# A change to a kernel

A Trainium2 kernel in raw Bass. Each change is traced through the code before it is run; then its result is given, and at the end why.

## The inputs

From the reference program:

~~~python
kernel_name = 'mk_early_fusion_d1_tok_img512_r4_20bc75'
~~~

The reference program's inputs, by name, type and shape:

~~~text
x: float32 [128, 3, 224, 224]
txt: float32 [128, 77, 128]
L0_tok_W: float32 [128, 2352]
L0_tok_b: float32 [128]
L0_tok_class_token: float32 [1, 128]
L0_tok_pos_embed: float32 [65, 128]
L0_attn_Wq: float32 [128, 128]
L0_attn_Wk: float32 [128, 128]
L0_attn_Wv: float32 [128, 128]
L0_attn_Wr: float32 [128, 128]
L0_attn_alpha: float32 [128]
L0_attn_beta: float32 [128]
L0_ffn_Wq: float32 [1024, 128]
L0_ffn_bq: float32 [1024]
L0_ffn_keys: float32 [8, 2, 128, 64]
L0_ffn_w_down_embed: float32 [16384, 128]
L0_ffn_w_up_embed: float32 [16384, 128]
~~~

## The kernel

This version passes the check below. Parts that the changes do not touch are left out, as marked.

~~~python
from contextlib import ExitStack
import concourse.bass as bass
from concourse import mybir
F32 = mybir.dt.float32
U32 = mybir.dt.uint32
ALU = mybir.AluOpType
ACT = mybir.ActivationFunctionType
AX = mybir.AxisListType
P = 128
D = 128
GRID, PATCH, CH = 8, 28, 3
IMG = GRID * PATCH
# ... lines 13 to 15 left out
N_POS = N_IMG_TOK + N_TXT
# ... lines 17 to 28 left out
BANK = 512
HEADS, TOPK, EXP = 8, 8, 128
PAIRS = [(0, 1, 8), (1, 1, 4), (2, 2, 2), (4, 4, 1)]
N_CAND = sum(ni * nj for _, ni, nj in PAIRS)
ROW = 2 * D
GELU_C = 0.7978845608028654
GELU_K = 0.044715
def group_size(g):
    return N_POS - GRP * g if isinstance(g, int) and g == N_GRP - 1 else GRP
def run_skewed(eng, count, stages):
    deepest = max(lag for lag, _ in stages)
    def step(s, parity_of_step, pair):
        for lag, fn in stages:
            if isinstance(s, int):
                if 0 <= s - lag < count:
                    fn(s - lag, (s - lag) % BUFS, (s - lag) // BUFS)
            else:
                parity = (parity_of_step - lag) % BUFS
                fn(s - lag, parity, pair - (lag + parity - parity_of_step) // BUFS)
    first = -(-deepest // BUFS) * BUFS
    last = first + (count - 1 - first) // BUFS * BUFS
    for s in range(first):
        step(s, None, None)
    with eng.Fori(first // BUFS, last // BUFS) as pair:
# ... lines 53 to 58 left out
def wait_at_gate(eng, sem, value, gate):
    eng.wait_ge(sem, value)
    eng.sem_inc(gate, 1)
def new_semaphores(nc, ctx, prefix, names):
    return [ctx.enter_context(nc.semaphore(f"{prefix}_{n}")) for n in names.split()]
# ... lines 64 to 69 left out
def build_embed(nc, m, x, txt, tok_wT, tok_b, cls, pos, attn_w, alpha, beta, wqT, bq, keysT):
    with ExitStack() as ctx:
# ... lines 72 to 90 left out
        acc = m.ps[:, 0:2, :]
        tp = m.ps[0:KC, 2:2 + 2 * T_RING, :]
# ... lines 93 to 109 left out
        def _(act):
# ... lines 111 to 118 left out
            for half in range(2):
                act.dma_start(m.keys[64 * half:64 * half + 64, :, EXP * half:EXP * half + EXP],
                              keysT[64 * half:64 * half + 64]).then_inc(weights_in, 16)
            act.sem_inc(act_copied, T_RING)
# ... lines 123 to 131 left out
        def _(pool):
# ... lines 133 to 138 left out
            pool.iota(m.count[:, :], pattern=[[1, EXP]], base=0, channel_multiplier=0,
                      allow_small_or_imprecise_dtypes=True)
        @block.tensor
        def _(pe):
            pe.sem_inc(transposed, X_CREDIT)
            pe.sem_inc(chunk_done, T_RING)
# ... lines 145 to 175 left out
        def _(dve):
            dve.sem_inc(sorted_, X_RING)
            dve.sem_inc(dve_copied, T_RING)
            dve.sem_inc(acc_read, 1)
            dve.wait_ge(const_in, 16 * (N_CONST + 2))
            dve.tensor_tensor(m.h[:, 0, :], clsb, posb[:, 0, :], ALU.mult).then_inc(cls_made, 1)
            with dve.Fori(0, GRID) as gy:
# ... lines 183 to 193 left out
                for b in range(2):
                    at = gy * GRID + (1 + HALF * b)
                    last = dve.tensor_tensor(m.h[:, bass.ds(at, HALF), :], blocks_of(acc[:, b, :], HALF),
                                             posb[:, bass.ds(at, HALF), :], ALU.mult)
                last.then_inc(acc_read, 1)
def reciprocal_deviations(nc, dve, act, m, step, root_done, variances_ready):
# ... lines 200 to 205 left out
    dve.tensor_scalar(t[:, :], var, EPS, None, ALU.add).then_inc(step, 1)
# ... lines 207 to 209 left out
    dve.tensor_tensor(t[:, :], t[:, :], m.rstd[:, :], ALU.mult).then_inc(step, 1)
    dve.wait_ge(step, variances_ready + 3)
    dve.tensor_tensor(t[:, :], t[:, :], m.rstd[:, :], ALU.mult).then_inc(step, 1)
    dve.wait_ge(step, variances_ready + 4)
    dve.tensor_scalar(t[:, :], t[:, :], -0.5, 1.5, ALU.mult, ALU.add).then_inc(step, 1)
    dve.wait_ge(step, variances_ready + 5)
    dve.tensor_tensor(m.rstd[:, :], m.rstd[:, :], t[:, :], ALU.mult).then_inc(step, 1)
    dve.wait_ge(step, variances_ready + 6)
def group_statistics(dve, m, at, n, step, before, gate):
    dve.sem_inc(gate, 1)
    for j in range(n):
        last = dve.bn_stats(m.bn6[:, j, :], m.h[:, at + j, :])
# ... lines 222 to 224 left out
        last = dve.bn_aggr(m.bn2[:, j, :], m.bn6[:, j, :])
# ... lines 226 to 228 left out
def build_statistics(nc, m):
    with ExitStack() as ctx:
# ... lines 231 to 233 left out
        def _(dve):
            dve.tensor_scalar(m.alphab[:, :], m.alphab[:, :], SCALE, None, ALU.mult)
            dve.tensor_scalar(m.betab[:, :], m.betab[:, :], SCALE, None, ALU.mult)
# ... lines 237 to 260 left out
def softmax_stages(nc, m, b, sems, r_bank, total):
# ... lines 262 to 271 left out
    def divide(pool):
        def fn(g, p, pair):
# ... lines 274 to 276 left out
            pool.tensor_tensor(w, w, bcast_last(b.rec[p][:, 0:n], D), ALU.mult).then_inc(divided, 1)
        return fn
    def sum_up(pe):
        def fn(g, p, pair):
            n = group_size(g)
            pe.wait_ge(divided, g + 1)
            pe.matmul(total[:, 0:n * D], m.ident[:, :], b.w[p][:, 0:n * D], start=isinstance(g, int) and g == 0,
                      stop=isinstance(g, int) and g == N_GRP - 1, skip_group_check=True).then_inc(summed, 1)
        return fn
    return exps, divide, sum_up
def build_query(nc, m):
    b = Softmax(m)
    with ExitStack() as ctx:
# ... lines 290 to 293 left out
        turn = [m.ps[:, p, :] for p in range(BUFS)]
        q = [m.ps[:, 2 + p, :] for p in range(BUFS)]
        total = m.ps[:, 4, :]
# ... lines 297 to 299 left out
        def _(pool):
            def norm(g, p, pair):
# ... lines 302 to 307 left out
                pool.tensor_tensor(x, x, m.rstd[:, bass.ds(at, n)].unsqueeze(2).to_broadcast([P, n, D]),
                                   ALU.mult).then_inc(normed, 1)
            run_skewed(pool, N_GRP, [(0, norm), (2, divide(pool))])
        @block.sync
        def _(sp):
            for p in range(BUFS):
                sp.sem_inc(saved[p], 16)
# ... lines 315 to 322 left out
        def _(act):
            act.sem_inc(copied, BUFS)
            act.sem_inc(exped, BUFS)
# ... lines 326 to 333 left out
        def _(pe):
            pe.sem_inc(turned, BUFS)
            pe.sem_inc(projected, BUFS)
            pe.sem_inc(summed, BUFS)
# ... lines 338 to 352 left out
        def _(dve):
            dve.sem_inc(logits, BUFS)
            dve.sem_inc(weighed, BUFS)
            def logit(g, p, pair):
# ... lines 357 to 360 left out
                dve.tensor_tensor(s, blocks_of(q[p][:, 0:n * D], n), bcast_mid(m.alphab[:, :], n), ALU.mult).then_inc(step, 1)
                dve.wait_ge(step, g + 1)
                dve.tensor_reduce(b.neg_max[p][:, 0:n], s, AX.X, ALU.max, negate=True).then_inc(logits, 1)
            def weigh(g, p, pair):
# ... lines 365 to 370 left out
                dve.tensor_tensor(hg, hg, q_g, ALU.add)
                dve.tensor_tensor(b.w[p][:, 0:n * D], b.e[p][:, 0:n * D], q[p][:, 0:n * D], ALU.mult).then_inc(weighed, 1)
            run_skewed(dve, N_GRP, [(0, logit), (1, weigh)])
            dve.wait_ge(summed, N_GRP + BUFS)
            dve.tensor_reduce(m.gq[:, :], total.rearrange("p (n d) -> p d n", d=D), AX.X, ALU.add).then_inc(done, 1)
def build_key(nc, m):
    b = Softmax(m)
    with ExitStack() as ctx:
# ... lines 379 to 381 left out
        k = [m.ps[:, p, :] for p in range(BUFS)]
        total = m.ps[:, 2, :]
# ... lines 384 to 393 left out
        def _(pe):
            pe.sem_inc(k_ready, BUFS)
            pe.sem_inc(summed, BUFS)
# ... lines 397 to 405 left out
        def _(act):
            act.sem_inc(exped, BUFS)
# ... lines 408 to 412 left out
        def _(dve):
            dve.sem_inc(r_ready, BUFS)
            dve.sem_inc(logits, BUFS)
            dve.sem_inc(weighed, BUFS)
            def logit(g, p, pair):
# ... lines 418 to 422 left out
                dve.tensor_tensor(r, blocks_of(k[p][:, 0:n * D], n), bcast_mid(m.gq[:, :], n), ALU.mult).then_inc(r_ready, 1)
                dve.wait_ge(r_ready, g + 1 + BUFS)
                dve.tensor_tensor(s, r, bcast_mid(m.betab[:, :], n), ALU.mult).then_inc(step, 1)
                dve.wait_ge(step, g + 1)
                dve.tensor_reduce(b.neg_max[p][:, 0:n], s, AX.X, ALU.max, negate=True).then_inc(logits, 1)
            def weigh(g, p, pair):
# ... lines 429 to 432 left out
                dve.tensor_tensor(b.w[p][:, 0:n * D], b.e[p][:, 0:n * D], b.r[p][:, 0:n * D], ALU.mult).then_inc(weighed, 1)
            run_skewed(dve, N_GRP, [(0, logit), (1, weigh)])
            dve.wait_ge(summed, N_GRP + BUFS)
            dve.tensor_reduce(m.gk[:, :], total.rearrange("p (n d) -> p d n", d=D), AX.X, ALU.add).then_inc(done, 1)
def build_value(nc, m, hmid):
    with ExitStack() as ctx:
        (stored, gate, gk_turned, gk_copied, v_ready, kv_ready, o_ready, step, added, root_done) = new_semaphores(
            nc, ctx, "v", "stored gate gk_turned gk_copied v_ready kv_ready o_ready step added root_done")
        v = [m.ps[:, p, :] for p in range(BUFS)]
        out = [m.ps[:, 2 + p, :] for p in range(BUFS)]
        gk_ps = m.ps[:, 4, 0:P]
# ... lines 444 to 455 left out
        def _(pe):
            pe.sem_inc(v_ready, BUFS)
            pe.sem_inc(o_ready, BUFS)
# ... lines 459 to 473 left out
        def _(dve):
            dve.sem_inc(kv_ready, BUFS)
            dve.sem_inc(added, BUFS)
# ... lines 477 to 479 left out
            def times_key(g, p, pair):
# ... lines 481 to 483 left out
                dve.tensor_tensor(blocks_of(kv[p][:, 0:n * D], n), blocks_of(v[p][:, 0:n * D], n),
                                  bcast_mid(gkT, n), ALU.mult).then_inc(kv_ready, 1)
            def add(g, p, pair):
# ... lines 487 to 489 left out
                dve.tensor_tensor(hg, hg, blocks_of(out[p][:, 0:n * D], n), ALU.add).then_inc(added, 1)
                dve.wait_ge(added, g + 1 + BUFS)
                group_statistics(dve, m, g * GRP, n, step, g * 3, gate)
            run_skewed(dve, N_GRP, [(0, times_key), (2, add)])
# ... lines 494 to 497 left out
GATHERED = 3
ROUND_POS = GATHERED + 1
ROUNDS = N_POS // ROUND_POS
TAIL_POS = N_POS - ROUNDS * ROUND_POS
STEPS = GATHERED * HEADS
PREP = dict(norm=0, top_a=2, top_b=3, pairs=4, index=5)
DENSE_PREP = dict(norm=3, top_a=5, top_b=6, pairs=7)
HALF_HEADS = HEADS // 2
CHUNK_BLOCKS = 8
BANK_BLOCKS = BANK // P
CHUNK_RING = 4
TABLE_CHUNKS = EXP // CHUNK_BLOCKS
ROUND_CHUNKS = 2 * TABLE_CHUNKS
S_BANKS = EXP // BANK_BLOCKS
HOT = 4
ITEMS = P // (2 * HOT)
DOWN_AT = {0: 3, 1: 3, 2: 3, 3: 3, 4: 2, 5: 2}
ITEMS_AT = {**dict.fromkeys(range(6, 12), 2), **dict.fromkeys(range(12, 16), 1)}
UP_AT = dict.fromkeys(range(16, 24), 2)
FIRST_ITEM_STEP = min(ITEMS_AT)
def share(table, at):
    before = sum(n for s, n in table.items() if s < at)
    return list(range(before, before + table.get(at, 0)))
assert sum(DOWN_AT.values()) == sum(UP_AT.values()) == TABLE_CHUNKS and sum(ITEMS_AT.values()) == ITEMS
class Window:
    def __init__(self, r, buf, dense=True, first=False, last=False):
        self.r, self.buf, self.dense, self.first = r, buf, dense, first
        self.tile = r * GATHERED + buf
        self.pos = r * ROUND_POS + buf
        self.next_buf = (buf + 1) % GATHERED
        self.next_round = r + 1 if buf == GATHERED - 1 else r
        self.next_pos = self.next_round * ROUND_POS + self.next_buf
        self.prep = r * ROUND_POS + (2 + buf)
# ... lines 531 to 536 stand in the diff
    with eng.Fori(1, ROUNDS - 1) as r:
        for buf in range(GATHERED):
            run(Window(r, buf))
    for buf in range(GATHERED):
        run(Window(ROUNDS - 1, buf, last=True))
    for buf in range(TAIL_POS):
        run(Window(ROUNDS, buf, dense=False))
def build_experts(nc, m, table, down_t, up_t, hmid, out):
    with ExitStack() as ctx:
        (xn_made, x_turned, x_copied, q_made, q_biased, scored, keys_step, picked, weight_in,
         weights_exped, found) = new_semaphores(
            nc, ctx, "p", "xn_made x_turned x_copied q_made q_biased scored keys_step picked weight_in "
            "weights_exped found")
        (dots, gelu_in, tanhed, valued, diag_made, rows_used, gathering, sum_read, dve_gate) = new_semaphores(
            nc, ctx, "g", "dots gelu_in tanhed valued diag_made rows_used gathering sum_read dve_gate")
        rows_in = [ctx.enter_context(nc.semaphore(f"g_rows_in{h}")) for h in range(HEADS)]
        (split_step, split_made, split_turned, coef_made, hot_made, hot_scaled, g_made, v_done, s_made,
         s_taken, up_used, dense_read) = new_semaphores(
            nc, ctx, "d", "split_step split_made split_turned coef_made hot_made hot_scaled g_made v_done s_made "
            "s_taken up_used dense_read")
        chunk_in = [ctx.enter_context(nc.semaphore(f"d_chunk_in{i}")) for i in range(CHUNK_RING)]
        h_in = [ctx.enter_context(nc.semaphore(f"h_in{b}")) for b in range(GATHERED)]
        h_stored = [ctx.enter_context(nc.semaphore(f"h_stored{b}")) for b in range(GATHERED)]
        dense_in, dense_res_in, dense_stored = new_semaphores(nc, ctx, "h", "dense_in dense_res_in dense_stored")
        n_rows, n_v, n_ring = HEADS * TOPK * ROW, EXP * P, CHUNK_RING * CHUNK_BLOCKS * P
        assert n_rows + n_v + n_ring <= BIG
        rows = m.big[:, 0:n_rows].rearrange("p (s r) -> p s r", r=ROW)
        v = m.big[:, n_rows:n_rows + n_v].rearrange("p (b t) -> p b t", t=P)
        ring = m.big[:, n_rows + n_v:n_rows + n_v + n_ring].rearrange(
            "p (c b k) -> p c b k", c=CHUNK_RING, b=CHUNK_BLOCKS)
        o = 0
# ... lines 568 to 573 left out
        xn = [take(D) for _ in range(GATHERED + 1)]
# ... lines 575 to 577 left out
        best = take(2 * HEADS * TOPK)
        best_no = take(2 * HEADS * TOPK, U32)
        cand = take(HEADS * N_CAND)
        cand_expert = take(HEADS * N_CAND)
        top = take(HEADS * TOPK)
        top_no = take(HEADS * TOPK, U32)
        hit = take(HEADS * TOPK * N_CAND)
        expert = take(HEADS * TOPK)
        experts = [take(HEADS * TOPK, U32) for _ in range(GATHERED + 1)]
        wexp = take(HEADS * TOPK)
        wsum = take(HEADS)
        weight = [take(HEADS * TOPK) for _ in range(GATHERED + 1)]
        h_buf = [take(D) for _ in range(GATHERED)]
        dot = take(HEADS * TOPK)
        square = take(TOPK)
        gin = take(2 * TOPK)
        th = take(2 * TOPK)
        half_xw = take(2 * TOPK)
        value = take(2 * TOPK)
        diag = take(2 * TOPK * P)
        dense_h = take(D)
        dense_res = take(D)
        e1_no = take(HEADS * TOPK, U32)
        e2_no = take(HEADS * TOPK, U32)
        split = take(3 * P).rearrange("p (c n k) -> p c n k", c=3, n=2)
        coef = take(3 * P // 2).rearrange("p (c t) -> p c t", c=3)
        hot1 = [take(HOT * EXP) for _ in range(2)]
        hot2 = [take(HOT * EXP) for _ in range(2)]
        hot2w = [take(HOT * EXP) for _ in range(2)]
        x_ps = m.ps[:, 0, 0:P]
# ... lines 608 to 617 stand in the diff
        def _(sp):
            def stream(r):
                for c in range(ROUND_CHUNKS):
                    src = down_t if c < TABLE_CHUNKS else up_t
                    at = c % TABLE_CHUNKS * CHUNK_BLOCKS * P
                    old = c - CHUNK_RING
                    if 0 <= old < TABLE_CHUNKS:
                        sp.wait_ge(s_made, r * S_BANKS + (old + 1) * (CHUNK_BLOCKS // BANK_BLOCKS))
                    else:
                        old = c if old < 0 else old - TABLE_CHUNKS + CHUNK_RING
                        sp.wait_ge(up_used, r * TABLE_CHUNKS + (old + 1))
                    sp.dma_start(ring[:, c % CHUNK_RING].rearrange("p b k -> p (b k)"),
                                 src[:, at:at + CHUNK_BLOCKS * P]).then_inc(chunk_in[c % CHUNK_RING], 16)
            with sp.Fori(0, ROUNDS) as r:
                stream(r)
        @block.gpsimd
        def _(pool):
            def gather(w):
                wait_at_gate(pool, found, w.tile + 1, gathering)
                for head in range(HEADS):
                    wait_at_gate(pool, rows_used, w.tile * HEADS + (head + 1), gathering)
                    for k in range(head * TOPK, (head + 1) * TOPK):
                        pool.indirect_dma_start(out=rows[:, k, :], out_offset=None, in_=table,
                                                in_offset=bass.IndirectOffsetOnAxis(
                                                    ap=experts[w.buf][:, k:k + 1], axis=0)).then_inc(rows_in[head], 16)
            windows(pool, gather)
        @block.scalar
        def _(act):
            def copy_turned(q, to):
                act.wait_ge(x_turned, q + 1)
                nc.scalar.activation(to, x_ps, ACT.Copy).then_inc(x_copied, 1)
            def bias_queries(q, half):
                act.wait_ge(q_made, q * 2 + (half + 1))
                act.wait_ge(scored, q * 2 + (half + 1))
                for i in range(HALF_HEADS):
                    head = half * HALF_HEADS + i
                    last = nc.scalar.activation(qT[:, head * P:(head + 1) * P], q_ps[:, i, :], ACT.Identity,
                                                bias=m.bq[:, head:head + 1])
                last.then_inc(q_biased, 1)
            def exp_weights(q):
                act.wait_ge(weight_in, q + 1)
                nc.scalar.activation(wexp, wexp, ACT.Exp).then_inc(weights_exped, 1)
            def load(b, pos):
                act.dma_start(h_buf[b], hmid[:, pos, :]).then_inc(h_in[b], 16)
            def store_and_load(w, head):
# ... lines 663 to 678 stand in the diff
                if w.buf == 1 and head == 4 and w.dense and not (isinstance(w.r, int) and w.r == ROUNDS - 1):
                    act.wait_ge(xn_made, w.prep)
                    act.dma_start(dense_h, hmid[:, w.pos + (ROUND_POS + GATHERED - 1), :]).then_inc(dense_in, 16)
            def take_scores(w, c):
                for b in range(c * CHUNK_BLOCKS // BANK_BLOCKS, (c + 1) * CHUNK_BLOCKS // BANK_BLOCKS):
                    act.wait_ge(s_made, w.r * S_BANKS + (b + 1))
                    nc.scalar.activation(v[:, b * BANK_BLOCKS:(b + 1) * BANK_BLOCKS, :], work_ps[b % 2][:, :, :],
                                         ACT.Gelu_apprx_tanh).then_inc(s_taken, 1)
            def scale_hot(w, c):
                act.wait_ge(hot_made, w.r * ITEMS + (c + 1))
                for i in range(HOT):
                    t = c * HOT + i
# ... lines 691 to 703 stand in the diff
                                                scale=value[:, i:i + 1])
                last.then_inc(diag_made, 1)
            def run(w):
                for head in range(HEADS):
                    at = w.buf * HEADS + head
                    if w.prep is not None and head == PREP["norm"]:
                        copy_turned(w.prep, xT)
                    if w.dense_prep is not None and head == DENSE_PREP["norm"]:
                        copy_turned(w.dense_prep, dense_xT)
                    down, items = (share(DOWN_AT, at), share(ITEMS_AT, at)) if w.dense else ([], [])
                    for c in down[:1]:
                        take_scores(w, c)
                    if items and items[0] == 0:
                        scale_hot(w, 0)
# ... lines 718 to 724 stand in the diff
                        if c + 1 < ITEMS:
                            scale_hot(w, c + 1)
                    for prep, when in ((w.prep, PREP), (w.dense_prep, DENSE_PREP)):
                        if prep is None:
                            continue
                        if head == when["norm"]:
                            bias_queries(prep, 0)
                        if head == when["norm"] + 1:
                            bias_queries(prep, 1)
                        if head == when["pairs"]:
                            exp_weights(prep)
                    store_and_load(w, head)
            act.sem_inc(diag_made, DIAG_CREDIT)
            act.sem_inc(s_taken, S_CREDIT)
            for b in range(GATHERED):
                load(b, b)
            act.dma_start(dense_h, hmid[:, GATHERED, :]).then_inc(dense_in, 16)
            for q, to in enumerate((xT, dense_xT)):
                copy_turned(q, to)
                bias_queries(q, 0)
# ... lines 745 to 751 stand in the diff
            act.wait_ge(dense_stored, 16 * ROUNDS)
        @block.tensor
        def _(pe):
            pe.sem_inc(scored, 2)
            pe.sem_inc(rows_used, ROWS_CREDIT)
            pe.sem_inc(up_used, CHUNK_RING)
            def turn(q, b):
                pe.wait_ge(xn_made, q + 1)
                pe.transpose(x_ps, xn[b], m.ident[:, :]).then_inc(x_turned, 1)
            def query(q, half, xT_of):
                pe.wait_ge(x_copied, q + 1)
                pe.wait_ge(q_biased, q * 2 + half) if not (isinstance(q, int) and q * 2 + half == 0) else None
                for i in range(HALF_HEADS):
                    head = half * HALF_HEADS + i
                    last = pe.matmul(q_ps[:, i, :], m.wqT[:, head * P:(head + 1) * P], xT_of, start=True, stop=True)
                last.then_inc(q_made, 1)
            def score(q, half):
                pe.wait_ge(q_biased, q * 2 + (half + 1))
                pe.wait_ge(picked, q * 2 + (half + 1))
                for i in range(HALF_HEADS):
                    head = half * HALF_HEADS + i
                    last = pe.matmul(s_ps[:, 2 * i:2 * i + 2, :], qT[:, head * P:(head + 1) * P],
                                     m.keys[:, head, :], start=True, stop=True)
                last.then_inc(scored, 1)
            def dense_down(w, c):
                pe.wait_ge(chunk_in[c % CHUNK_RING], w.r * (16 * ROUND_CHUNKS // CHUNK_RING) + 16 * (c // CHUNK_RING + 1))
                for b in range(CHUNK_BLOCKS):
                    bank, col = divmod(c * CHUNK_BLOCKS + b, BANK_BLOCKS)
                    if col == 0:
                        pe.wait_ge(s_taken, w.r * S_BANKS + (bank + 1))
                    last = pe.matmul(work_ps[bank % 2][:, col, :], ring[:, c % CHUNK_RING, b, :], dense_xT, start=True, stop=True)
                    if col == BANK_BLOCKS - 1:
# ... lines 784 to 801 stand in the diff
                for b in range(CHUNK_BLOCKS):
                    block_no = c * CHUNK_BLOCKS + b
# ... lines 804 to 816 stand in the diff
            def run(w):
                for head in range(HEADS):
                    at = w.buf * HEADS + head
                    preps = [(q, when, b, xt) for q, when, b, xt in (
                        (w.prep, PREP, w.next_buf, xT), (w.dense_prep, DENSE_PREP, GATHERED, dense_xT)) if q is not None]
                    for q, when, b, xt in preps:
                        if head == when["norm"]:
                            turn(q, b)
                        if head == when["norm"] + 1:
                            score(q, 0)
                            query(q, 1, xt)
                    if w.dense:
                        if at == 1:
                            pe.wait_ge(split_made, w.r + 1)
                            for i in range(3):
                                last = pe.transpose(split_ps[:, i, :], split[:, i].rearrange("p n k -> p (n k)"), m.ident[:, :])
                            last.then_inc(split_turned, 1)
                        for c in share(DOWN_AT, at):
                            dense_down(w, c)
                        for c in share(ITEMS_AT, at)[:1]:
# ... lines 837 to 843 stand in the diff
                    for q, when, b, xt in preps:
                        if head == when["norm"]:
                            query(q, 0, xt)
                        if head == when["top_a"]:
                            score(q, 1)
            for q, b, xt in ((0, 0, xT), (1, GATHERED, dense_xT)):
                turn(q, b)
                query(q, 0, xt)
                score(q, 0)
# ... lines 853 to 864 stand in the diff
            def best_keys(q, half):
                wait_at_gate(dve, scored, q * 2 + (half + 3), dve_gate)
                at = half * HALF_HEADS * 2
                for i in range(2 * HALF_HEADS):
                    last = dve.max(best[:, (at + i) * TOPK:(at + i + 1) * TOPK], s_ps[:, i, :])
                last.then_inc(keys_step, 1)
                wait_at_gate(dve, keys_step, q * KEYS_STEPS + (half + 1), dve_gate)
                for i in range(2 * HALF_HEADS):
                    j = slice((at + i) * TOPK, (at + i + 1) * TOPK)
                    last = dve.max_index(best_no[:, j], best[:, j], s_ps[:, i, :])
                last.then_inc(picked, 1)
            def best_pairs(q):
                dve.wait_ge(picked, q * 2 + 3)
                sc = best.rearrange("p (h c r) -> p h c r", c=2, r=TOPK)
                no = best_no.rearrange("p (h c r) -> p h c r", c=2, r=TOPK)
                sums = cand.rearrange("p (h c) -> p h c", c=N_CAND)
                numbers = cand_expert.rearrange("p (h c) -> p h c", c=N_CAND)
                at = 0
                for i0, ni, nj in PAIRS:
                    for i in range(i0, i0 + ni) if nj > 1 else [i0]:
                        w = nj if nj > 1 else ni
                        shape = [P, HEADS, w]
                        rank = slice(i, i + 1) if nj > 1 else slice(i0, i0 + ni)
                        dve.tensor_tensor(sums[:, :, at:at + w], sc[:, :, 0, rank].to_broadcast(shape),
                                          sc[:, :, 1, 0:nj].to_broadcast(shape), ALU.add)
                        last = dve.scalar_tensor_tensor(
                            out=numbers[:, :, at:at + w], in0=no[:, :, 0, rank].to_broadcast(shape), scalar=float(EXP),
                            in1=no[:, :, 1, 0:nj].to_broadcast(shape), op0=ALU.mult, op1=ALU.add)
                        at += w
                last.then_inc(keys_step, 1)
# ... lines 895 to 905 left out
            def expert_numbers(q, b, signal):
# ... lines 907 to 912 left out
                dve.tensor_tensor(by_head, by_head,
                                  cand_expert.rearrange("p (h c) -> p h c", c=N_CAND).unsqueeze(2)
                                  .to_broadcast([P, HEADS, TOPK, N_CAND]), ALU.mult).then_inc(keys_step, 1)
                dve.wait_ge(keys_step, q * KEYS_STEPS + 6)
                dve.tensor_reduce(expert, hits, AX.X, ALU.add).then_inc(keys_step, 1)
                dve.wait_ge(keys_step, q * KEYS_STEPS + 7)
                dve.tensor_copy(experts[b], expert).then_inc(signal, 1)
                dve.wait_ge(weights_exped, q + 1)
                w = wexp.rearrange("p (h r) -> p h r", r=TOPK)
                dve.tensor_reduce(wsum, w, AX.X, ALU.add).then_inc(keys_step, 1)
                dve.wait_ge(keys_step, q * KEYS_STEPS + 8)
                dve.reciprocal(wsum, wsum).then_inc(keys_step, 1)
                dve.wait_ge(keys_step, q * KEYS_STEPS + 9)
                return dve.tensor_tensor(weight[b].rearrange("p (h r) -> p h r", r=TOPK), w, bcast_last(wsum, TOPK), ALU.mult)
            def split_pairs(w):
                expert_numbers(w.dense_q, GATHERED, split_step).then_inc(split_step, 1)
                dve.wait_ge(split_step, w.r * 3 + 2)
                number = experts[GATHERED]
                dve.tensor_scalar(e1_no, number, EXP.bit_length() - 1, None, ALU.logical_shift_right)
                dve.tensor_scalar(e2_no, number, EXP - 1, None, ALU.bitwise_and).then_inc(split_step, 1)
                dve.wait_ge(split_step, w.r * 3 + 3)
                dve.tensor_copy(split[:, 0], bcast_mid(e1_no, 2))
                dve.tensor_copy(split[:, 1], bcast_mid(e2_no, 2))
                dve.tensor_copy(split[:, 2], bcast_mid(weight[GATHERED], 2)).then_inc(split_made, 1)
            def take_coef(w):
                dve.wait_ge(split_turned, w.r + 1)
                for side in range(2):
                    part = slice(P // 2 * side, P // 2 * (side + 1))
                    last = dve.tensor_copy(coef[part], split_ps[part, :, P // 2 * side:P // 2 * (side + 1)])
                last.then_inc(coef_made, 1)
            def make_hot(w, c):
                if c == 0:
                    dve.wait_ge(coef_made, w.r + 1)
                for hot, row in ((hot1, 0), (hot2, 1)):
                    last = dve.tensor_tensor(blocks_of(hot[c % 2], HOT), bcast_mid(m.count[:, :], HOT),
# ... lines 948 to 961 stand in the diff
                weigh_values(w, c)
            def down(w, head):
                x = dot[:, head * TOPK:(head + 1) * TOPK]
                pair = slice((head % 2) * TOPK, (head % 2 + 1) * TOPK)
                dve.wait_ge(rows_in[head], w.tile * (16 * TOPK) + 16 * TOPK)
                for k in range(TOPK):
                    row = rows[:, head * TOPK + k, 0:D]
                    last = dve.tensor_tensor_reduce(row, row, xn[w.buf], 1.0, 0.0, ALU.mult, ALU.add, x[:, k:k + 1])
                last.then_inc(dots, 1)
                dve.wait_ge(dots, w.tile * (2 * HEADS) + (2 * head + 1))
                dve.tensor_tensor(square, x, x, ALU.mult).then_inc(dots, 1)
                dve.scalar_tensor_tensor(out=half_xw[:, pair], in0=x, scalar=0.5,
                                         in1=weight[w.buf][:, head * TOPK:(head + 1) * TOPK], op0=ALU.mult, op1=ALU.mult)
# ... lines 975 to 986 stand in the diff
                    items = share(ITEMS_AT, at) if w.dense else []
                    if w.prep is not None and head == PREP["norm"]:
                        dve.wait_ge(h_in[w.next_buf], w.next_round * 16 + 16)
                        normalise(h_buf[w.next_buf], w.next_pos, w.next_buf)
                    if w.dense_prep is not None and head == DENSE_PREP["norm"]:
                        dve.wait_ge(dense_in, w.r * 16 + 32)
                        normalise(dense_h, w.r * ROUND_POS + (ROUND_POS + GATHERED), GATHERED)
# ... lines 994 to 999 stand in the diff
                    if w.dense and at == 2:
                        take_coef(w)
                    if w.prep is not None:
                        if head == PREP["top_a"]:
                            best_keys(w.prep, 0)
                        if head == PREP["top_b"]:
                            best_keys(w.prep, 1)
                        if head == PREP["pairs"]:
                            best_pairs(w.prep)
                        if head == PREP["index"]:
                            expert_numbers(w.prep, w.next_buf, found)
                    if w.dense_prep is not None:
                        if head == DENSE_PREP["top_a"]:
                            best_keys(w.dense_prep, 0)
                        if head == DENSE_PREP["top_b"]:
                            best_keys(w.dense_prep, 1)
                        if head == DENSE_PREP["pairs"]:
# ... lines 1017 to 1031 stand in the diff
            best_keys(0, 1)
            best_pairs(0)
            expert_numbers(0, 0, found)
            dve.wait_ge(dense_in, 16)
            normalise(dense_h, GATHERED, GATHERED)
            best_keys(1, 0)
# ... lines 1038 to 1043 stand in the diff
          down_t, up_t, out):
    hmid = nc.dram_tensor("hmid", (P, N_POS, D), F32, kind="Internal").ap()
    m = Core()
    with ExitStack() as ctx:
        def sb(name, shape):
            return ctx.enter_context(nc.sbuf_tensor(name, shape, F32))
        m.big = sb("big", [P, BIG])
        m.scratch = sb("scratch", [P, SCRATCH])
        m.h = m.big[:, 0:N_POS * D].rearrange("p (n d) -> p n d", d=D)
        m.work = m.big[:, N_POS * D:2 * N_POS * D]
        top = SCRATCH
        def keep(n):
            nonlocal top
            top -= n
            return m.scratch[:, top:top + n]
        m.attn_w = keep(4 * D).rearrange("p (n d) -> p n d", d=D)
        m.alphab, m.betab, m.gq, m.gk = (keep(D) for _ in range(4))
        m.newton = keep(N_POS)
        m.bn6 = keep(GRP * 6).rearrange("p (n k) -> p n k", k=6)
        m.bn2 = keep(GRP * 2).rearrange("p (n k) -> p n k", k=2)
        m.small = top
        m.ident = sb("ident", [P, P])
        m.wqT = sb("wqT", [P, HEADS * P])
        m.bq = sb("bq", [P, HEADS])
        m.keys = sb("keys", [P, HEADS, 2 * EXP])
        m.count = sb("count", [P, EXP])
        m.stat = sb("stat", [P, N_POS, 2])
        m.rstd = sb("rstd", [P, N_POS])
        m.ps = ctx.enter_context(nc.psum_tensor("ps", [P, 8, BANK], F32))
        build_embed(nc, m, x, txt, tok_wT, tok_b, cls, pos, [wq, wk, wv, wr], alpha, beta, ffn_wqT, ffn_bq, keysT)
        build_statistics(nc, m)
# ... lines 1075 to 1078 left out
def kernel(**inputs):
# ... lines 1080 to 1084 left out
    data = {
# ... lines 1086 to 1092 left out
        "keysT": a["L0_ffn_keys"].transpose(1, 3, 0, 2).reshape(P, HEADS, EXP),
        "table": np.concatenate([down, up], axis=1),
        "down_t": down.reshape(EXP, EXP, D).transpose(2, 1, 0).reshape(D, EXP * EXP),
        "up_t": up.reshape(EXP, EXP * D),
# ... lines 1097 to 1102 left out
    build(nc, *aps.values(), out)
    r = run_bass_kernel_spmd(nc, [{f"in_{k}": v for k, v in data.items()}], core_ids=[0])
    return r.results[0]["out_h"]
~~~

## The check

Each version is built for the chip and then run in the instruction-level simulator with its race detector on. The run must end, and the outputs must be finite and agree with the reference within bounds. A version can fail by a data race, a semaphore race, a deadlock, NaN or inf, wrong values, a read of memory that it has not written, or a refusal by the build. The simulator fills memory that was never written with NaN and refuses most reads of bytes that still belong to an earlier tile.

## Change 1, to the kernel above

~~~diff
--- before.py
+++ after.py
@@ -531,6 +531,13 @@
         self.dense_prep = None if last or not dense or buf < GATHERED - 1 else r * ROUND_POS + (ROUND_POS + 1)
         if not dense:
             self.prep = r * ROUND_POS + (1 + buf) if buf < TAIL_POS - 1 else None
+def earlier(w, head, lag):
+    if w.first and w.buf == 0 and head < lag:
+        return None
+    return w.tile - int(head < lag), (w.buf - int(head < lag)) % GATHERED, (head - lag) % HEADS, w.tile * HEADS + (head - lag)
+def last_step(lag):
+    tile = ROUNDS * GATHERED + TAIL_POS - 1
+    return tile, TAIL_POS - 1, HEADS - 1 - lag, tile * HEADS + HEADS - 1 - lag
 def windows(eng, run):
     for buf in range(GATHERED):
         run(Window(0, buf, first=True))
@@ -608,10 +615,10 @@
         split_ps = m.ps[:, 0, P:4 * P].rearrange("p (c t) -> p c t", c=3)
         q_ps = m.ps[:, 1, :].rearrange("p (h i) -> p h i", i=P)
         s_ps = m.ps[:, 2:4, :].rearrange("p b (h e) -> p (b h) e", e=EXP)
-        up_ps = m.ps[:, 4, 0:D]
+        up_ps = [m.ps[:, 4, b * D:(b + 1) * D] for b in range(GATHERED)]
         dense_ps = m.ps[:, 5, 0:D]
         work_ps = [m.ps[:, 6 + b, :].rearrange("p (n k) -> p n k", k=P) for b in range(2)]
-        S_CREDIT, ROWS_CREDIT, DIAG_CREDIT = 2, HEADS, 2
+        S_CREDIT, ROWS_CREDIT, DIAG_CREDIT, V_CREDIT, SUM_CREDIT = 2, HEADS, 2, 2, GATHERED
         KEYS_STEPS = 9
         block = ctx.enter_context(nc.Block())
         @block.sync
@@ -663,16 +670,16 @@
                 b = (w.buf - 1) % GATHERED
                 r = w.r if w.buf else w.r - 1
                 if not (w.first and w.buf == 0):
-                    if head == 1:
-                        act.wait_ge(sum_read, w.tile + 1)
+                    if head == 4:
+                        act.wait_ge(sum_read, w.tile + SUM_CREDIT)
                         act.dma_start(out[:, w.pos - 1 if w.buf else w.pos - 2, :], h_buf[b]).then_inc(h_stored[b], 16)
-                    if head == 3 and w.dense and not (isinstance(r, int) and r == ROUNDS - 1 and b >= TAIL_POS):
+                    if head == 6 and w.dense and not (isinstance(r, int) and r == ROUNDS - 1 and b >= TAIL_POS):
                         act.wait_ge(h_stored[b], r * 16 + 16)
                         load(b, (r + 1) * ROUND_POS + b)
-                if w.buf == 0 and head == 2 and not w.first:
+                if w.buf == 0 and head == 3 and not w.first:
                     act.wait_ge(dense_read, w.r + 1)
                     act.dma_start(out[:, w.pos - 1, :], dense_res).then_inc(dense_stored, 16)
-                if w.buf == 0 and head == 4 and w.dense:
+                if w.buf == 0 and head == 6 and w.dense:
                     if not w.first:
                         act.wait_ge(dense_stored, w.r * 16)
                     act.dma_start(dense_res, hmid[:, w.pos + GATHERED, :]).then_inc(dense_res_in, 16)
@@ -691,13 +698,15 @@
                     last = nc.scalar.activation(hot2w[c % 2][:, i * EXP:(i + 1) * EXP], hot2[c % 2][:, i * EXP:(i + 1) * EXP],
                                                 ACT.Copy, scale=coef[:, 2, t:t + 1])
                 last.then_inc(hot_scaled, 1)
-            def head_values(w, head):
+            def tanh(w, head):
                 k = head % 2
                 act.wait_ge(gelu_in, w.tile * HEADS + (head + 1))
                 nc.scalar.activation(th[:, k * TOPK:(k + 1) * TOPK], gin[:, k * TOPK:(k + 1) * TOPK], ACT.Tanh,
                                      scale=GELU_C * GELU_K).then_inc(tanhed, 1)
-                act.wait_ge(valued, w.tile * HEADS + (head + 1))
-                act.wait_ge(rows_used, w.tile * HEADS + (head - 1 + ROWS_CREDIT))
+            def diagonals(tile, b, head, s):
+                k = head % 2
+                act.wait_ge(valued, s + 1)
+                act.wait_ge(rows_used, s + (ROWS_CREDIT - 1))
                 for k8 in range(TOPK):
                     i = k * TOPK + k8
                     last = nc.scalar.activation(diag[:, i * P:(i + 1) * P], m.ident[:, :], ACT.Copy,
@@ -718,7 +727,9 @@
                     for c in items[:1]:
                         if c + 1 < ITEMS:
                             scale_hot(w, c + 1)
-                    head_values(w, head)
+                    tanh(w, head)
+                    if earlier(w, head, 1):
+                        diagonals(*earlier(w, head, 1))
                     for c in down[1:]:
                         take_scores(w, c)
                     for c in items[1:]:
@@ -745,7 +756,8 @@
                 bias_queries(q, 1)
                 exp_weights(q)
             windows(act, run)
-            act.wait_ge(sum_read, ROUNDS * GATHERED + TAIL_POS + 1)
+            diagonals(*last_step(0))
+            act.wait_ge(sum_read, ROUNDS * GATHERED + TAIL_POS + SUM_CREDIT)
             act.dma_start(out[:, N_POS - 1, :], h_buf[TAIL_POS - 1]).then_inc(h_stored[TAIL_POS - 1], 16)
             for b in range(GATHERED):
                 act.wait_ge(h_stored[b], 16 * (ROUNDS + (1 if b < TAIL_POS else 0)))
@@ -784,18 +796,20 @@
                         last.then_inc(s_made, 1)
             def lay_out(w, c):
                 pe.wait_ge(hot_scaled, w.r * ITEMS + (c + 1))
-                pe.wait_ge(v_done, w.r * ITEMS + (c + 1))
                 if c == 0:
                     pe.wait_ge(s_taken, w.r * S_BANKS + (S_BANKS + S_CREDIT))
-                for i in range(HOT):
+                for bank in range(2):
+                    pe.wait_ge(v_done, w.r * (2 * ITEMS) + (2 * c + bank + 1))
                     for side in range(2):
                         part = slice(P // 2 * side, P // 2 * (side + 1))
-                        last = pe.matmul(work_ps[side][:, i, :], hot1[c % 2][part, i * EXP:(i + 1) * EXP],
-                                         hot2w[c % 2][part, i * EXP:(i + 1) * EXP], start=True, stop=True)
-                last.then_inc(g_made, 1)
+                        for j in range(HOT // 2):
+                            i = HOT // 2 * bank + j
+                            last = pe.matmul(work_ps[bank][:, HOT // 2 * side + j, :], hot1[c % 2][part, i * EXP:(i + 1) * EXP],
+                                             hot2w[c % 2][part, i * EXP:(i + 1) * EXP], start=True, stop=True)
+                    last.then_inc(g_made, 1)
             def dense_up(w, c):
                 if c == 0:
-                    pe.wait_ge(v_done, w.r * ITEMS + (ITEMS + 1))
+                    pe.wait_ge(v_done, w.r * (2 * ITEMS) + (2 * ITEMS + V_CREDIT))
                     pe.wait_ge(dense_read, w.r + 1)
                 n = TABLE_CHUNKS + c
                 pe.wait_ge(chunk_in[n % CHUNK_RING], w.r * (16 * ROUND_CHUNKS // CHUNK_RING) + 16 * (n // CHUNK_RING + 1))
@@ -804,13 +818,13 @@
                     last = pe.matmul(dense_ps, v[:, block_no, :], ring[:, n % CHUNK_RING, b, :],
                                      start=(block_no == 0), stop=(block_no == EXP - 1), skip_group_check=True)
                 last.then_inc(up_used, 1)
-            def head_sum(w, head):
+            def head_sum(tile, b, head, s):
                 if head == 0:
-                    pe.wait_ge(sum_read, w.tile + 1)
-                pe.wait_ge(diag_made, w.tile * HEADS + (head + 1 + DIAG_CREDIT))
+                    pe.wait_ge(sum_read, tile + 1)
+                pe.wait_ge(diag_made, s + (1 + DIAG_CREDIT))
                 for k in range(TOPK):
                     i = (head % 2) * TOPK + k
-                    last = pe.matmul(up_ps, diag[:, i * P:(i + 1) * P], rows[:, head * TOPK + k, D:ROW],
+                    last = pe.matmul(up_ps[b], diag[:, i * P:(i + 1) * P], rows[:, head * TOPK + k, D:ROW],
                                      start=(head == 0 and k == 0), stop=(head == HEADS - 1 and k == TOPK - 1),
                                      skip_group_check=True)
                 last.then_inc(rows_used, 1)
@@ -837,7 +851,8 @@
                             lay_out(w, c)
                         for c in share(UP_AT, at):
                             dense_up(w, c)
-                    head_sum(w, head)
+                    if earlier(w, head, 2):
+                        head_sum(*earlier(w, head, 2))
                     if w.dense:
                         for c in share(ITEMS_AT, at)[1:]:
                             lay_out(w, c)
@@ -853,12 +868,14 @@
                 query(q, 1, xt)
                 score(q, 1)
             windows(pe, run)
+            head_sum(*last_step(1))
+            head_sum(*last_step(0))
         @block.vector
         def _(dve):
             dve.sem_inc(picked, 1)
-            dve.sem_inc(sum_read, 1)
+            dve.sem_inc(sum_read, SUM_CREDIT)
             dve.sem_inc(dense_read, 1)
-            dve.sem_inc(v_done, 1)
+            dve.sem_inc(v_done, V_CREDIT)
             def normalise(h, pos, b):
                 dve.tensor_scalar(xn[b], h, m.stat[:, pos, 0:1], m.rstd[:, bass.ds(pos, 1)],
                                   ALU.subtract, ALU.mult).then_inc(xn_made, 1)
@@ -948,14 +965,14 @@
                                              bcast_last(coef[:, row, c * HOT:(c + 1) * HOT], EXP), ALU.is_equal)
                 last.then_inc(hot_made, 1)
             def weigh_values(w, c):
-                dve.wait_ge(g_made, w.r * ITEMS + (c + 1))
                 if c == 0:
                     dve.wait_ge(s_taken, w.r * S_BANKS + (S_BANKS + S_CREDIT))
-                for side in range(2):
-                    t = P // 2 * side + c * HOT
-                    values = v[:, :, t:t + HOT].rearrange("p b t -> p t b")
-                    last = dve.tensor_tensor(values, values, work_ps[side][:, 0:HOT, :], ALU.mult)
-                last.then_inc(v_done, 1)
+                for bank in range(2):
+                    dve.wait_ge(g_made, w.r * (2 * ITEMS) + (2 * c + bank + 1))
+                    t = c * HOT + bank * (HOT // 2)
+                    values = v.rearrange("p b (s t) -> p s t b", s=2)[:, :, t:t + HOT // 2, :]
+                    dve.tensor_tensor(values, values, work_ps[bank].rearrange("p (s t) b -> p s t b", s=2),
+                                      ALU.mult).then_inc(v_done, 1)
             def item(w, c):
                 if c + 1 < ITEMS:
                     make_hot(w, c + 1)
@@ -975,12 +992,19 @@
                 dve.wait_ge(dots, w.tile * (2 * HEADS) + (2 * head + 2))
                 dve.scalar_tensor_tensor(out=gin[:, pair], in0=square, scalar=1.0 / GELU_K, in1=x,
                                          op0=ALU.add, op1=ALU.mult).then_inc(gelu_in, 1)
-            def gelu(w, head):
+            def gelu(tile, b, head, s):
                 pair = slice((head % 2) * TOPK, (head % 2 + 1) * TOPK)
-                dve.wait_ge(tanhed, w.tile * HEADS + (head + 1))
-                dve.wait_ge(diag_made, w.tile * HEADS + (head + 1))
+                dve.wait_ge(tanhed, s + 1)
+                dve.wait_ge(diag_made, s + 1)
                 dve.scalar_tensor_tensor(out=value[:, pair], in0=th[:, pair], scalar=1.0, in1=half_xw[:, pair],
                                          op0=ALU.add, op1=ALU.mult).then_inc(valued, 1)
+            def add_sum(tiles, b):
+                dve.wait_ge(rows_used, tiles * HEADS + ROWS_CREDIT)
+                dve.tensor_tensor(h_buf[b], h_buf[b], up_ps[b], ALU.add).then_inc(sum_read, 1)
+            def add_dense(rounds):
+                dve.wait_ge(dense_res_in, rounds * 16)
+                dve.wait_ge(up_used, rounds * TABLE_CHUNKS + CHUNK_RING)
+                dve.tensor_tensor(dense_res, dense_res, dense_ps, ALU.add).then_inc(dense_read, 1)
             def run(w):
                 for head in range(HEADS):
                     at = w.buf * HEADS + head
@@ -994,6 +1018,8 @@
                     for c in items[:1]:
                         item(w, c)
                     down(w, head)
+                    if earlier(w, head, 1):
+                        gelu(*earlier(w, head, 1))
                     if w.dense and at == 0:
                         w.dense_q = 1 if w.first else (w.r * ROUND_POS + 1)
                         split_pairs(w)
@@ -1017,15 +1043,13 @@
                             best_pairs(w.dense_prep)
                     if w.dense and at == FIRST_ITEM_STEP - 1:
                         make_hot(w, 0)
-                    gelu(w, head)
                     for c in items[1:]:
                         item(w, c)
-                dve.wait_ge(rows_used, w.tile * HEADS + (HEADS + ROWS_CREDIT))
-                dve.tensor_tensor(h_buf[w.buf], h_buf[w.buf], up_ps, ALU.add).then_inc(sum_read, 1)
-                if w.dense and w.buf == GATHERED - 1:
-                    dve.wait_ge(dense_res_in, w.r * 16 + 16)
-                    dve.wait_ge(up_used, w.r * TABLE_CHUNKS + (TABLE_CHUNKS + CHUNK_RING))
-                    dve.tensor_tensor(dense_res, dense_res, dense_ps, ALU.add).then_inc(dense_read, 1)
+                    if not (w.first and w.buf == 0):
+                        if head == 3:
+                            add_sum(w.tile, (w.buf - 1) % GATHERED)
+                        if head == 1 and w.buf == 0:
+                            add_dense(w.r)
             dve.wait_ge(h_in[0], 16)
             normalise(h_buf[0], 0, 0)
             best_keys(0, 0)
@@ -1038,6 +1062,8 @@
             best_keys(1, 1)
             best_pairs(1)
             windows(dve, run)
+            gelu(*last_step(0))
+            add_sum(ROUNDS * GATHERED + TAIL_POS, TAIL_POS - 1)
 BIG = 36864
 SCRATCH = 11600
 def build(nc, x, txt, tok_wT, tok_b, cls, pos, wq, wk, wv, wr, alpha, beta, ffn_wqT, ffn_bq, keysT, table,
~~~

### Trace

1. Hunks in order.
- `earlier`/`last_step`: give (tile, buf, head, global step s) of a lagged step.
- `up_ps` becomes three slices of PSUM bank 4; `V_CREDIT` = 2, `SUM_CREDIT` = 3.
- `store_and_load`: store moves to head 4, reload to 6, dense store to 3, `dense_res` load to 6.
- `head_values` splits into `tanh` and `diagonals`; ACT runs `diagonals` at lag 1, with a tail call.
- `lay_out`: matmuls grouped per bank of `work_ps` (banks 6, 7), both `side`s in each bank; `g_made`, `v_done` count twice per item.
- `dense_up`: `v_done` threshold rescaled.
- `head_sum`: lag 2, writes `up_ps[b]`; two tail calls.
- DVE credits change; `weigh_values` works per bank with 4-D views.
- `gelu` at lag 1; `add_sum` at head 3, `add_dense` at head 1 of the next window; tail calls.

2. Lag indices. Python-level `head < lag` gives for tile 1, head 0, lag 2: tile 0, buf 0, head 6, s = 8−2 = 6. Correct. `last_step(1)` is head 6 of the last tile, `last_step(0)` head 7: the steps the loop leaves undone. `earlier(...)` returns a non-empty tuple or None, so the `if` is legal with a register `w.r`.

3. Chain `gelu`, `diagonals`, `head_sum`. `gelu(s)` waits `tanhed >= s+1` and `diag_made >= s+1`; with credit 2 that is `diagonals(s-2)` done, the last reader of this `value` pair. `diagonals(s)` waits `valued >= s+1` and `rows_used >= s+7`; credit 8 means `head_sum(s-2)` done, the last reader of this `diag` half. `head_sum(s)` waits `diag_made >= s+3`, which is `diagonals(s)`. Positions: `gelu(s)` and `diagonals(s)` at step s+1, `head_sum(s)` at step s+2. `diagonals(s)` at step s+1 needs `head_sum(s-2)` from PE step s. Waits point backwards or along the step. `down(s+2)` rewrites `gin`, `half_xw` after `gelu(s)`, which waited on `tanhed >= s+1`. `tanh(s+2)` rewrites `th` after `diagonals(s)` waited on `valued`.

4. Gather credit. Rows of step s wait `rows_used >= s+1`, that is `head_sum(s-8)`, issued at PE step s−6; `down(s)` comes six steps later. The weights `weight[b]` end `expert_numbers` at head 5, `down` of the next tile reads them after intervening waits on `dots`. No cycle.

5. `up_ps[b]` and bank 4: the reads against the writes. `head_sum(T, head 0)` runs at PE step (T, 2) and waits `sum_read >= T+1`. With credit 3 this means only `add_sum` for tile T−3 is done, the last reader of the same slice. Real numbers: T = 1 needs `sum_read >= 2`, met by the credit alone. `add_sum(1, 0)` runs at DVE step (1, 3), waits `rows_used >= 16`, i.e. `head_sum(7)` done, then reads `up_ps[0]`, bank 4 columns 0–127. PE meanwhile writes `up_ps[1]`, columns 128–255, all 128 partitions.

6. Is that read ordered against those writes? `head_sum(s=8)` needs `diag_made >= 11`; `add_sum` follows `gelu(10)`, which waits `diag_made >= 11`, i.e. `diagonals(8)`, not `head_sum(8)`. `head_sum(9)` needs `diagonals(9)`, which needs `gelu(9)`, issued before `add_sum`, and `head_sum(7)`. `head_sum(10)` needs `gelu(10)`, also before `add_sum`. So `head_sum(8)`, `(9)` and `(10)` have no semaphore path to or from the DVE read. `head_sum(11)` needs `gelu(11)` at DVE step (1, 4), after it. The Trainium skill, "PSUM — Partial Sum Buffer", states that two engines on one bank × quadrant collide even at disjoint columns, and that guarding must be by bank, not address. This is an unordered TensorE write against a VectorE read in bank 4, first at tile 1, head 3, and in every tile after. Previously `head_sum` at head 0 waited for the previous tile's `add`, which closed it.

7. Written bits in bank 4. `start` of tile T clears bits over the bank, not data. Tile T−1's group ended with `head_sum` at PE step (T, 1), before that start at (T, 2); its data stays readable. Values in the slices are right.

8. `lay_out` and row tiles. `hot1[..][part]` starts at partition 0 for side 0 and 64 for side 1, K = 64: two row tiles. Before, side chose the bank. Now `work_ps[bank][:, 2*side + j, :]` takes both sides with no wait between them. The same PSUM page says different row tiles may not write one bank at once and that software must synchronise them; measured as error 1004. This is a second bank conflict, first at step `at` = 6 of round 0, before the one in step 6 (at = 11).

9. `v_done`/`g_made` counts. Round 0, c = 0: waits `v_done >= 1`, `>= 2`, met by credit 2. c = 1, bank 0: `>= 3`, first weigh of bank 0 done; bank 1: `>= 4`. Last, c = 15: 31, 32. `dense_up` waits 32+2 = 34, all weighs. `weigh_values` waits `g_made >= 2c+bank+1`. Consistent. Index map: slot 2·side+j holds t = 64·side + c·4 + 2·bank + j; the view `p s t b` of `v` at `t:t+2` matches. One PSUM input, three free dims: legal for VectorE. `make_hot(c+2)` follows `weigh_values(c)`, which saw both `g_made` increments, so `hot1`, `hot2` reuse is closed; `scale_hot(c+2)` inherits this through `hot_made`.

10. Stores. At (T, 4) `sum_read >= T+3` means T adds done, the add for tile T−1 at DVE (T, 3). Reload at head 6 waits `h_stored[b]`. That buffer, (buf−1)%3, is normalised at head 0 of the next window after `h_in`; ACT step 6 does not depend on it. Tail: adds total N = ROUNDS·3+TAIL_POS, wait N+3, met by the last `add_sum`.

11. `add_dense(r)` at (buf 0, head 1) waits `dense_res_in >= 16r` and `up_used >= 16r+4`: round r−1 complete. It raises `dense_read` to r+1; the ACT store at head 3 waits r+1; the load at head 6 waits `dense_stored >= 16r`; `dense_up` c = 0 at step 16 waits r+1, keeping bank 5 exclusive. The tail window `ROUNDS`, buf 0, performs the last one, given TAIL_POS ≥ 1, which `h_buf[TAIL_POS - 1]` presumes; `N_POS` is among the lines left out.

12. Bank 0. `split_ps` transposes at `at == 1`, `take_coef` at 2 and `turn` are unchanged in place. PE's wait on `split_made` at step 1 precedes `head_sum(s-2)`; DVE's `split_pairs` at step 0 needs only `gelu(s-1)`, needing `diagonals(s-3)` from earlier steps. That resolves without a cycle.

13. Weighing. Counts, indices and credits agree, no deadlock or wrong value is found. Two PSUM bank conflicts remain: row tiles sharing banks 6/7 in `lay_out` (met first), and the DVE read of `up_ps[b]` unordered against `head_sum` writes into bank 4 on every tile. How finely the detector tracks PSUM, the Trainium skill does not say; byte-level tracking would let both through. The forecast is a data race by bank conflict.

Verdict before the run: it fails with a data race (chance of passing: 22 in 100).

### Result

The version failed with a data race.

~~~text
PsumBankConflict: PSUM bank conflict (core 0): PE WRITE(ps) and the earlier PE WRITE(ps) both use PSUM bank 6, partitions 0-31, and nothing orders them: the earlier instruction is PE instruction #3597 and engine PE is only synchronized with PE instructions through #3587. PSUM collision: two Tensor Engine matmuls from different row tiles (stationary operands at SBUF partitions 0 and 64, tiling mode 64x128) write the same PSUM bank quadrant (partitions 0-127 and 0-127) without ordering. The PE array runs different row tiles of one tiling mode concurrently; on trn2 this is NRT error 1004 (PSUM_COLLISION) at 4 or more fp32 columns per matmul and silently wrong sums at 1-2 columns.
Prior Instruction I-7530 :  PE Matmult out=[dt.float32@ps_set+3200:[[4096, 128], [1, 128]]] in=[dt.float32@scratch_set+10128:[[11600, 64], [1, 128]], dt.float32@scratch_set+8080:[[11600, 64], [1, 128]]] start_tensor_calc=True stop_tensor_calc=True tile_size=(64, 128) tile_position=(0, 0) 
Current Instruction I-7531 :  PE Matmult out=[dt.float32@ps_set+3328:[[4096, 128], [1, 128]]] in=[dt.float32@scratch_set+752400:[[11600, 64], [1, 128]], dt.float32@scratch_set+750352:[[11600, 64], [1, 128]]] start_tensor_calc=True stop_tensor_calc=True tile_size=(64, 128) tile_position=(64, 0) 
~~~

## Trying a fix

Step 8 found it: prior I-7530 (`ps_set+3200`, bank 6 slot 1, row tile 0) is side 0; current I-7531 (`ps_set+3328`, slot 2, row tile 64) is side 1. Repair: one side per bank. Step 6's bank 4 conflict also needs an order, with the add ahead of PE step 2.

~~~diff
--- before.py
+++ after.py
@@ -799,12 +799,10 @@
                 if c == 0:
                     pe.wait_ge(s_taken, w.r * S_BANKS + (S_BANKS + S_CREDIT))
-                for bank in range(2):
-                    pe.wait_ge(v_done, w.r * (2 * ITEMS) + (2 * c + bank + 1))
-                    for side in range(2):
-                        part = slice(P // 2 * side, P // 2 * (side + 1))
-                        for j in range(HOT // 2):
-                            i = HOT // 2 * bank + j
-                            last = pe.matmul(work_ps[bank][:, HOT // 2 * side + j, :], hot1[c % 2][part, i * EXP:(i + 1) * EXP],
-                                             hot2w[c % 2][part, i * EXP:(i + 1) * EXP], start=True, stop=True)
+                for side in range(2):
+                    pe.wait_ge(v_done, w.r * (2 * ITEMS) + (2 * c + side + 1))
+                    part = slice(P // 2 * side, P // 2 * (side + 1))
+                    for i in range(HOT):
+                        last = pe.matmul(work_ps[side][:, i, :], hot1[c % 2][part, i * EXP:(i + 1) * EXP],
+                                         hot2w[c % 2][part, i * EXP:(i + 1) * EXP], start=True, stop=True)
                     last.then_inc(g_made, 1)
             def dense_up(w, c):
@@ -821,5 +819,5 @@
             def head_sum(tile, b, head, s):
                 if head == 0:
-                    pe.wait_ge(sum_read, tile + 1)
+                    pe.wait_ge(sum_read, tile + SUM_CREDIT)
                 pe.wait_ge(diag_made, s + (1 + DIAG_CREDIT))
                 for k in range(TOPK):
@@ -968,10 +966,9 @@
                 if c == 0:
                     dve.wait_ge(s_taken, w.r * S_BANKS + (S_BANKS + S_CREDIT))
-                for bank in range(2):
-                    dve.wait_ge(g_made, w.r * (2 * ITEMS) + (2 * c + bank + 1))
-                    t = c * HOT + bank * (HOT // 2)
-                    values = v.rearrange("p b (s t) -> p s t b", s=2)[:, :, t:t + HOT // 2, :]
-                    dve.tensor_tensor(values, values, work_ps[bank].rearrange("p (s t) b -> p s t b", s=2),
-                                      ALU.mult).then_inc(v_done, 1)
+                for side in range(2):
+                    dve.wait_ge(g_made, w.r * (2 * ITEMS) + (2 * c + side + 1))
+                    t = P // 2 * side + c * HOT
+                    values = v[:, :, t:t + HOT].rearrange("p b t -> p t b")
+                    dve.tensor_tensor(values, values, work_ps[side][:, 0:HOT, :], ALU.mult).then_inc(v_done, 1)
             def item(w, c):
                 if c + 1 < ITEMS:
@@ -1047,5 +1044,5 @@
                         item(w, c)
                     if not (w.first and w.buf == 0):
-                        if head == 3:
+                        if head == 1:
                             add_sum(w.tile, (w.buf - 1) % GATHERED)
                         if head == 1 and w.buf == 0:
~~~

Each work bank now takes one row tile, and the two counts per item still fit `v_done` and `g_made`. `head_sum` for tile T starts after the add for T-1. That add moves to DVE head 1, since at head 3 `best_keys` would wait for a `score` behind the blocked PE. Its own wait is for `head_sum(8T-1)` from PE head 1, and no cycle appears. The remaining risk is an unseen conflict elsewhere. Chance of passing: 85 in 100.

The patched version passed the check.

The run passed in the simulator and was not run on a chip. It confirms the row-tile repair; the bank 4 edits were not tested alone, so the need for them rests on code. The patch cures the fault and keeps the lagged stages and two signals per item. It gives up mixing sides in a bank and letting the next tile's `head_sum` matmuls start before the add is done, so the three `up_ps` slices no longer buy that overlap.

## Why change 1 failed

The message and the Trainium skill, "PSUM — Partial Sum Buffer", agree on the rule: different row tiles of one tiling mode may not write one bank × quadrant without synchronisation. At 128 columns a chip would be harmed too, with error 1004. The `v_done` wait stands before the `side` loop and so orders nothing inside it. Before the change `work_ps[side]` gave each row tile its own bank. The bank 4 conflict was never reported, as the failing run stopped earlier.

The trace in hindsight. Step 8 decided it: right lines, rule and first place.

Step 6 is partly false: "`head_sum(8)`, `(9)` and `(10)` have no semaphore path". At `at` = 11 the items are 10 and 11. PE issues `lay_out(11)` after `head_sum(9)`, and DVE waits on its `g_made` before `add_sum`, so 8 and 9 are ordered. `head_sum(10)` stays unordered, so that fault stands by the code, though no run showed it. The patched version closes it with the `SUM_CREDIT` wait and the earlier add.

Step 12, "needs only `gelu(s-1)`", is false: `split_pairs` also waits on `weights_exped` and follows the `rows_in` wait in `down`.

The result settles step 13's doubt for two PE writes: the checker tracks bank × quadrant, since the two outputs' columns are disjoint. Step 11's "`N_POS` is among the lines left out" is false: the line `N_POS = N_IMG_TOK + N_TXT` is printed, and only its two terms are left out, so TAIL_POS ≥ 1 stayed an assumption.

To carry over. When a change regroups matmul outputs among PSUM banks, check that matmuls of different row tiles of one tiling mode (operands that start at different partitions) do not write one bank × quadrant without a semaphore wait or an explicit drain between them; disjoint columns and program order do not suffice.
